# A change to a kernel

A Trainium2 kernel in raw Bass. Each change is traced through the code before it is run; then its result is given, and at the end why.

## The inputs

From the reference program:

~~~python
kernel_name = 'mk_flamingo_gated_d2_seqx_r8_5a30d8'
~~~

The reference program's inputs, by name, type and shape:

~~~text
x: float32 [4, 256, 256]
ctx_2048: float32 [4, 256, 256]
g_xattn: float32 [2]
g_ffn: float32 [2]
L0_xattn_Wq: float32 [256, 256]
L0_xattn_bq: float32 [256]
L0_xattn_Wkv: float32 [256, 512]
L0_xattn_bkv: float32 [512]
L0_xattn_Wp: float32 [256, 256]
L0_xattn_bp: float32 [256]
L0_ffn_router_weight: float32 [32, 256]
L0_ffn_e_bias: float32 [32]
L0_ffn_Wg: float32 [32, 176, 256]
L0_ffn_Wu: float32 [32, 176, 256]
L0_ffn_Wd: float32 [32, 256, 176]
L0_ffn_sWg: float32 [352, 256]
L0_ffn_sWu: float32 [352, 256]
L0_ffn_sWd: float32 [256, 352]
L1_ffn_gate_w: float32 [256, 32]
L1_ffn_wg: float32 [32, 256, 96]
L1_ffn_wu: float32 [32, 256, 96]
L1_ffn_wd: float32 [32, 96, 256]
L1_ffn_sg: float32 [256, 192]
L1_ffn_su: float32 [256, 192]
L1_ffn_sd: float32 [192, 256]
~~~

## The kernel

This version passes the check below. Parts that the changes do not touch are left out, as marked.

~~~python
from contextlib import ExitStack
import concourse.bass as bass
from concourse import mybir
F32 = mybir.dt.float32
F32R = mybir.dt.float32r
F16 = mybir.dt.float16
BF16 = mybir.dt.bfloat16
ALU = mybir.AluOpType
ACT = mybir.ActivationFunctionType
AX = mybir.AxisListType
P = 128
T = 1024
NT = T // P
D = 256
KD = D // P
BANK = 512
NH = T // BANK
HEADS0, HD0 = 16, 16
Q_PARTS = (0, 0, 0, 1, 1, 1, 2, 2)
# ... lines 20 to 25 stand in the diff
SMIN = 1e-8
BATCH, SEQ = 4, 256
HEADS1, HD1 = 8, 32
EXPERTS = 32
ROWS = P // EXPERTS
GROUPS, GTOP = 8, 4
BIG = 3.0e38
EPS = 1e-5
RING = 4
class Chain:
    def __init__(self, engine, done):
        self.engine, self.done, self.count = engine, done, 0
    def __call__(self, instruction):
        self.count += 1
        instruction.then_inc(self.done, 1)
        self.engine.wait_ge(self.done, self.count)
def build(nc, a, dbg=None):
    ctx = ExitStack()
    with ctx:
# ... lines 45 to 51 left out
        def bank16(b, dt):
            return bank(b).bitcast(dt)
# ... lines 54 to 56 left out
        ctxT = sb("ctxT", [P, KD, T])
        actT_hi = sb("actT_hi", [P, KD, T], F32R)
        actT_lo = sb("actT_lo", [P, KD, T], F32R)
        wp_raw = sb("wp_raw", [P, KD, D])
        wp_hi = sb("wp_hi", [P, KD, D], F32R)
        wp_lo = sb("wp_lo", [P, KD, D], F32R)
        rw_raw = sb("rw_raw", [P, 2, KD, EXPERTS])
        rw_hi = sb("rw_hi", [P, 2, KD, EXPERTS], F32R)
        rw_lo = sb("rw_lo", [P, 2, KD, EXPERTS], F32R)
        bp_b = sb("bp_b", [P, D])
        eb_b = sb("eb_b", [P, EXPERTS])
        gates = sb("gates", [P, 4])
        tgate = sb("tgate", [P, 4])
        ident = sb("ident", [P, P])
        ident16 = sb("ident16", [P, P], F16)
        identb = sb("identb", [P, P], BF16)
        sv = sb("sv", [P, KD])
        out_scale = sb("out_scale", [P, KD])
        v16 = sb("v16", [P, NT, D], BF16)
        osb = sb("osb", [P, NT, D])
        stats = sb("stats", [P, NT, 6])
        mv = sb("mv", [P, NT, 2])
        rstd = sb("rstd", [P, NT])
        half = sb("half", [P, NT])
        comb_p = sb("comb_p", [P, T])
# ... lines 82 to 98 stand in the diff
            wkv_hi = sb("wkv_hi", [P, KD, 2 * D], F32R, prep)
            wkv_lo = sb("wkv_lo", [P, KD, 2 * D], F32R, prep)
            bq_b = sb("bq_b", [P, D], F32, prep)
            bk_b = sb("bk_b", [P, D], F32, prep)
            bv_c = sb("bv_c", [P, KD], F32, prep)
            tok = sb("tok", [P, NT, D], F32, prep)
            tok2 = sb("tok2", [P, NT, D], F32, prep)
            q_rows = sb("q_rows", [P, NT * HEADS0, PAIRS, HD0], BF16, prep)
            amax = sb("amax", [P, NT * HEADS0], F32, prep)
            step_of = sb("step_of", [P, NT * HEADS0], F32, prep)
# ... lines 109 to 115 stand in the diff
        nmax = sb("nmax", [P, 2])
        esum = sb("esum", [P, HEADS0, NT])
        rden = sb("rden", [P, 2, NT])
        wraw = sb("wraw", [P, RING, 3 * D])
        whi = sb("whi", [P, RING, 3 * D], F32R)
        wlo = sb("wlo", [P, RING, 3 * D], F32R)
        h_hi = sb("h_hi", [P, 2, T], F32R)
        h_lo = sb("h_lo", [P, 2, T], F32R)
        kspace = kflat.bitcast(F32)
        qspace = qstack[:, :, :].rearrange("p a n -> p (a n)").bitcast(F32)
        taken = {"k": 0, "q": 0}
        def view(which, n):
            space, at = (kspace, taken["k"]) if which == "k" else (qspace, taken["q"])
            taken[which] = at + n
            return space[:, at:at + n]
        s_g = view("k", T)
        u_c = view("k", T)
        h_f = view("k", T)
        yT = view("k", KD * T).rearrange("p (k t) -> p k t", k=KD)
# ... lines 135 to 160 left out
        def norm_stats(dve, step, src, done):
            for t in range(NT):
                step(dve.bn_stats(stats[:, t, :], src[:, t, :])) if t == NT - 1 else \
                    dve.bn_stats(stats[:, t, :], src[:, t, :])
            for t in range(NT):
                last = dve.bn_aggr(mv[:, t, :], stats[:, t, :])
            last.then_inc(done, 1)
        def norm_rstd(pool, step, stats_ready, done):
            pool.wait_ge(stats_ready, 1)
            step(pool.tensor_scalar(rstd[:, :], mv[:, :, 1], 1.0, EPS, ALU.mult, ALU.add))
            pool.tensor_tensor(rstd[:, :], rstd[:, :], half[:, :], ALU.pow).then_inc(done, 1)
        def norm_apply(dve, rstd_ready, done):
            dve.wait_ge(rstd_ready, 1)
            for t in range(NT):
                dve.tensor_scalar(xn[:, t, :], x[:, t, :], mv[:, t, 0:1], rstd[:, t:t + 1],
                                  ALU.subtract, ALU.mult).then_inc(done, 1)
        c1 = {n: sem("c1_" + n) for n in (
            "dve", "pool", "act", "ident", "wkv_hi", "wkv_lo", "wq_hi", "wq_lo", "ctx_hi", "ctx_lo", "stats",
# ... lines 179 to 185 stand in the diff
        by_head = "p t (h d) -> p (t h) d"
        tokh = tok[:, :, :].rearrange(by_head, h=HEADS0)
        tokh2 = tok2[:, :, :].rearrange(by_head, h=HEADS0)
        def over_dims(v):
            return v.unsqueeze(2).to_broadcast([P, NT * HEADS0, HD0])
        def stack_out(copy, i):
            dst = (kstack, qstack)[i // HEADS0]
            return copy(dst[:, i % HEADS0, :], bank16(6 + i % 2, BF16))
        with nc.Block() as block:
            @block.sync
            def _(sp):
                for k in range(KD):
                    sp.dma_start(ctxT[:, k, :], a["ctxT"][k * P:(k + 1) * P, :]).then_inc(ld["ctxT"], 16)
                sp.dma_start(x[:, :, :], a["x"].rearrange("(n p) d -> p n d", p=P)).then_inc(ld["x"], 16)
                sp.dma_start(wq_raw, a["Wq"].rearrange("(k p) n -> p k n", p=P)).then_inc(ld["wq"], 16)
                sp.dma_start(ctok[:, :, :], a["ctx"].rearrange("(n p) d -> p n d", p=P)).then_inc(ld["ctok"], 16)
                sp.dma_start(wp_raw[:, :, :], a["Wp"].rearrange("(k p) n -> p k n", p=P)).then_inc(ld["wp"], 16)
                sp.dma_start(rw_raw[:, :, :, :], a["rw"].rearrange("l (k p) n -> p l k n", p=P)).then_inc(ld["rw"], 16)
            @block.gpsimd
            def _(pool):
                step = Chain(pool, c1["pool"])
                pool.memset(half[:, :], -0.5)
                step(pool.memset(ident[:, :], 0.0))
                step(pool.affine_select(out=ident[:, :], in_=ident[:, :], compare_op=ALU.not_equal, fill=1.0,
                                        base=0, pattern=[[-1, P]], channel_multiplier=1))
                pool.tensor_copy(ident16[:, :], ident[:, :]).then_inc(c1["ident"], 1)
                pool.tensor_copy(identb[:, :], ident[:, :]).then_inc(c1["ident"], 1)
                pool.wait_ge(c1["wkv_hi"], 1)
                pool.tensor_tensor(wkv_lo[:, :, :], wkv_raw, wkv_hi[:, :, :].bitcast(F32),
                                   ALU.subtract).then_inc(c1["wkv_lo"], 1)
                norm_rstd(pool, step, c1["stats"], c1["rstd"])
# ... lines 217 to 235 stand in the diff
                act.dma_start(bk_b[:, :], a["bk"].partition_broadcast(P)).then_inc(ld["b"], 16)
                act.dma_start(bv_c[:, :], a["bv"]).then_inc(ld["b"], 16)
                act.dma_start(bq_b[:, :], a["bq"].partition_broadcast(P)).then_inc(ld["b"], 16)
                act.dma_start(bp_b[:, :], a["bp"].partition_broadcast(P)).then_inc(ld["b"], 16)
                act.dma_start(eb_b[:, :], a["e_bias"].partition_broadcast(P)).then_inc(ld["b"], 16)
                act.dma_start(gates[:, 0:2], a["g_xattn"].partition_broadcast(P)).then_inc(ld["g"], 16)
                act.dma_start(gates[:, 2:4], a["g_ffn"].partition_broadcast(P)).then_inc(ld["g"], 16)
                act.wait_ge(ld["wkv"], 16)
                act.activation(wkv_hi[:, :, :], wkv_raw, ACT.Copy).then_inc(c1["wkv_hi"], 1)
                act.wait_ge(ld["ctxT"], 32)
                for k in range(KD):
                    act.activation(actT_hi[:, k, :], ctxT[:, k, :], ACT.Copy).then_inc(c1["ctx_hi"], 1)
                act.wait_ge(ld["wq"], 16)
                act.activation(wq_hi[:, :, :], wq_raw, ACT.Copy).then_inc(c1["wq_hi"], 1)
                act.wait_ge(ld["g"], 32)
                act.activation(tgate[:, :], gates[:, :], ACT.Tanh)
                act.wait_ge(ld["b"], 80)
                for c in range(KD):
                    for n in range(NH):
                        u = c * NH + n
                        act.wait_ge(c1["v_ps"], u + 1)
                        act.activation(vT[:, c, n * BANK:(n + 1) * BANK], bank(2 + u % 2), ACT.Identity,
                                       bias=bv_c[:, c:c + 1]).then_inc(c1["v_sb"], 1)
                for k in range(KD):
                    for n in range(NH):
                        u = k * NH + n
                        act.wait_ge(c1["x_ps"], u + 1)
                        act.activation(actT_hi[:, k, n * BANK:(n + 1) * BANK], bank(4 + u % 2),
                                       ACT.Copy).then_inc(c1["x_hi"], 1)
                act.wait_ge(c1["k_hat"], 1)
                act.activation(k_rows[:, :, 0, :], tokh, ACT.Copy).then_inc(c1["k_high"], 1)
                act.wait_ge(ld["wp"], 16)
                act.activation(wp_hi[:, :, :], wp_raw[:, :, :], ACT.Copy).then_inc(c1["late"], 1)
                act.wait_ge(ld["rw"], 16)
# ... lines 270 to 292 stand in the diff
                for k in range(KD):
                    dve.wait_ge(c1["ctx_hi"], k + 1)
                    dve.tensor_tensor(actT_lo[:, k, :], ctxT[:, k, :], actT_hi[:, k, :].bitcast(F32),
                                      ALU.subtract).then_inc(c1["ctx_lo"], 1)
                dve.wait_ge(ld["x"], 16)
                norm_stats(dve, step, x, c1["stats"])
                dve.wait_ge(ld["b"], 80)
                def evacuate(u, ps, sb_, bias_b):
                    dve.wait_ge(ps, u + 1)
                    dve.tensor_tensor(tok[:, 2 * u:2 * u + 2, :],
# ... lines 303 to 309 stand in the diff
                    step(dve.tensor_scalar(step_of[:, :], amax[:, :], 1.0 / QMAX, SMIN, ALU.mult, ALU.max))
                    step(dve.reciprocal(inv[:, :], step_of[:, :]))
                    if scale != 1.0:
                        step(dve.tensor_scalar(inv[:, :], inv[:, :], scale, None, ALU.mult))
# ... lines 314 to 322 stand in the diff
                for u in range(2):
                    evacuate(u, c1["k_ps"], c1["k_sb"], bk_b)
                norm_apply(dve, c1["rstd"], c1["xn"])
                for u in range(2, NT // 2):
                    evacuate(u, c1["k_ps"], c1["k_sb"], bk_b)
                dve.wait_ge(c1["k_sb"], NT // 2)
                for k in range(KD):
                    for n in range(NH):
                        u = k * NH + n
                        dve.wait_ge(c1["x_hi"], u + 1)
# ... lines 333 to 348 stand in the diff
                def stacks(first, last):
                    for i in range(first, last):
# ... lines 351 to 364 stand in the diff
                    for u in range(NT // 2):
                        if u >= 2:
                            pe.wait_ge(sb_, u - 1)
                        for j in range(2):
                            tt = slice((2 * u + j) * P, (2 * u + j + 1) * P)
                            for k in range(KD):
                                last = mm3(pe, bank(u % 2)[:, j * D:(j + 1) * D], actT_hi[:, k, tt],
                                           actT_lo[:, k, tt], w_hi[:, k, 0:D], w_lo[:, k, 0:D],
                                           start=k == 0, stop=k == KD - 1)
                        last.then_inc(ps, 1)
                pe.wait_ge(c1["wkv_lo"], 1)
                pe.wait_ge(c1["ctx_lo"], KD)
                project_tokens(wkv_hi, wkv_lo, c1["k_ps"], c1["k_sb"])
                for c in range(KD):
                    for n in range(NH):
                        u = c * NH + n
                        if u >= 2:
                            pe.wait_ge(c1["v_sb"], u - 1)
                        cols = slice(D + c * P, D + (c + 1) * P)
                        cut = slice(n * BANK, (n + 1) * BANK)
                        for k in range(KD):
                            last = mm3(pe, bank(2 + u % 2), wkv_hi[:, k, cols], wkv_lo[:, k, cols],
                                       actT_hi[:, k, cut], actT_lo[:, k, cut], start=k == 0, stop=k == KD - 1)
                        last.then_inc(c1["v_ps"], 1)
                pe.wait_ge(c1["ident"], 2)
                pe.wait_ge(c1["xn"], NT)
                for k in range(KD):
                    for n in range(NH):
                        u = k * NH + n
                        if u >= 2:
                            pe.wait_ge(c1["x_lo"], u - 1)
                        for j in range(BANK // P):
                            last = pe.transpose(bank(4 + u % 2)[:, j * P:(j + 1) * P],
                                                xn[:, n * (BANK // P) + j, k * P:(k + 1) * P], ident[:, :])
                        last.then_inc(c1["x_ps"], 1)
# ... lines 400 to 414 stand in the diff
                pe.wait_ge(c1["vi"], 1)
                for c in range(KD):
                    for t in range(NT):
                        last = pe.transpose(bank16(2 + c, BF16)[:, t * P:(t + 1) * P],
                                            viT[:, c, t * P:(t + 1) * P], identb[:, :])
# ... lines 420 to 425 stand in the diff
        if dbg == 1:
# ... lines 427 to 433 stand in the diff
            body(0, True, False)
            with engine.Fori(1, turns - 1) as turn:
                body(turn, False, False)
            body(turns - 1, False, True)
        wt = {layer: [sem(f"w_ld{layer}_{i}") for i in range(RING)] for layer in range(2)}
        TILES = {0: a["wffn0"].shape[0], 1: a["wffn1"].shape[0]}
        with nc.Block() as block:
            @block.sync
            def _(sp):
                for j in range(RING):
                    sp.dma_start(wraw[:, j, :], a["wffn0"][j]).then_inc(wt[0][j], 16)
            @block.tensor
            def _(pe):
                def scores(s, head):
                    s_now, u = s
                    z = 2 * (u % 2)
                    for n in range(NH):
                        last = pe.matmul(bank(z + n),
                                         qstack[:, :, :].rearrange("p a n -> p (a n)")[:, bass.ds(s_now * P, P)],
                                         kflat[:, bass.ds(head * T + n * BANK, BANK)],
                                         start=True, stop=True)
                    last.then_inc(c2["scores"], 1)
                def attend(turn, u):
                    s = turn * TURN + u
                    pe.wait_ge(c2["pT_act"], s + 1)
                    pe.wait_ge(c2["pT_dve"], s + 1)
                    head, qt = turn * 2 + u // NT, u % NT
                    for k in range(NT):
                        last = pe.matmul(bank(6 + (u // NT) % 2)[:, qt * HD0:(qt + 1) * HD0], pT[:, u % 2, k, :],
                                         v16[:, k, bass.ds(head * HD0, HD0)], start=k == 0, stop=k == NT - 1)
                    last.then_inc(c2["out_ps"], 1)
                def body(turn, first, last_turn):
                    for u in range(TURN):
                        s = turn * TURN + u
                        if first and u == 0:
                            for v in range(2):
                                scores((v, v), 0)
                        if not (last_turn and u >= TURN - 2):
                            pe.wait_ge(c2["exp"], s + 1)
                            scores((s + 2, u), turn * 2 + (u + 2) // NT)
                        pe.wait_ge(c2["p16"], s + 1)
# ... lines 475 to 481 stand in the diff
                        if not (first and u == 0):
                            if (u - 1) % NT == 0 and not first:
                                pe.wait_ge(c2["out_sb"], turn * 2 + (u - 1) // NT - 1)
                            attend(turn, u - 1)
                    if last_turn:
                        attend(turn, TURN - 1)
                in_turns(pe, HEADS0 // 2, body)
            @block.scalar
            def _(act):
                def copy_out(turn, u):
                    act.wait_ge(c2["pT_a"], turn * TURN + u + 1)
                    act.activation(pT[:, u % 2, 0:ACT_TILES, :],
                                   bank16(4, F16)[:, 0:ACT_TILES * P].rearrange("p (k q) -> p k q", q=P),
                                   ACT.Copy, bias=-LIFT).then_inc(c2["pT_act"], 1)
                def body(turn, first, last_turn):
                    for u in range(TURN):
# ... lines 498 to 508 left out
                in_turns(act, HEADS0 // 2, body)
            @block.vector
            def _(dve):
                def copy_out(turn, u):
                    dve.wait_ge(c2["pT_d"], turn * TURN + u + 1)
                    dve.tensor_scalar(pT[:, u % 2, ACT_TILES:NT, :],
                                      bank16(5, F16)[:, 0:(NT - ACT_TILES) * P].rearrange("p (k q) -> p k q", q=P),
                                      LIFT, None, ALU.subtract).then_inc(c2["pT_dve"], 1)
# ... lines 517 to 521 left out
                def head_out(turn, n):
# ... lines 523 to 525 left out
                    dve.tensor_tensor(osb[:, :, bass.ds(head * HD0, HD0)],
                                      bank(6 + n % 2)[:, 0:NT * HD0].rearrange("p (t d) -> p t d", t=NT),
                                      rden[:, n % 2, :].unsqueeze(2).to_broadcast([P, NT, HD0]),
                                      ALU.mult).then_inc(c2["out_sb"], 1)
# ... lines 530 to 547 left out
                in_turns(dve, HEADS0 // 2, body)
            @block.gpsimd
            def _(pool):
                def body(turn, first, last_turn):
                    for u in range(TURN):
# ... lines 553 to 557 left out
                        pool.tensor_scalar(p16[:, u % 2, :], e[:, u % 2, :], PMAX, LIFT, ALU.mult,
                                           ALU.add).then_inc(c2["p16"], 1)
                in_turns(pool, HEADS0 // 2, body)
        if dbg == 2:
            return
        def transposed(pe, src, ps, freed):
            for k in range(KD):
                for n in range(NH):
# ... lines 566 to 568 left out
                    for j in range(BANK // P):
                        last = pe.transpose(bank(4 + u % 2)[:, j * P:(j + 1) * P],
                                            src[:, n * (BANK // P) + j, k * P:(k + 1) * P], ident[:, :])
                    last.then_inc(ps, 1)
        def split_hi(act, ps, done, scale=None):
            for k in range(KD):
                for n in range(NH):
                    u = k * NH + n
                    act.wait_ge(ps, u + 1)
                    act.activation(actT_hi[:, k, n * BANK:(n + 1) * BANK], bank(4 + u % 2), ACT.Copy,
                                   scale=scale[:, k:k + 1] if scale is not None else 1.0).then_inc(done, 1)
        def split_lo(dve, hi_done, done, scale=None):
            for k in range(KD):
                for n in range(NH):
                    u = k * NH + n
                    cut = slice(n * BANK, (n + 1) * BANK)
                    dve.wait_ge(hi_done, u + 1)
                    if scale is None:
                        last = dve.tensor_tensor(actT_lo[:, k, cut], bank(4 + u % 2), actT_hi[:, k, cut].bitcast(F32),
                                                 ALU.subtract)
                    else:
                        last = dve.scalar_tensor_tensor(actT_lo[:, k, cut], bank(4 + u % 2), scale[:, k:k + 1],
                                                        actT_hi[:, k, cut].bitcast(F32), ALU.mult, ALU.subtract)
                    last.then_inc(done, 1)
        def router_product(pe, layer, out_bank, done):
            for t in range(NT):
                for k in range(KD):
                    tt = slice(t * P, (t + 1) * P)
                    last = mm3(pe, bank(out_bank)[:, t * EXPERTS:(t + 1) * EXPERTS], actT_hi[:, k, tt], actT_lo[:, k, tt],
                               rw_hi[:, layer, k, :], rw_lo[:, layer, k, :], start=k == 0, stop=k == KD - 1)
            last.then_inc(done, 1)
        def pick(dve, step, values, found, marked):
            for t in range(NT):
                last = dve.max(found[:, t, :], values[:, t, :])
            step(last)
            for t in range(NT):
                last = dve.match_replace(marked[:, t, :], found[:, t, :], values[:, t, :], -BIG)
            step(last)
        def combine(dve, step, scale, done):
            step(dve.tensor_tensor(chosen, chosen, score, ALU.mult))
            step(dve.tensor_reduce(den, chosen, AX.X, ALU.add))
            step(dve.tensor_scalar(den, den, 1e-20, None, ALU.add))
            step(dve.reciprocal(den, den))
            step(dve.tensor_tensor(chosen, chosen, den.unsqueeze(2).to_broadcast([P, NT, EXPERTS]), ALU.mult))
            dve.tensor_scalar(comb4, chosen.unsqueeze(3).to_broadcast([P, NT, EXPERTS, ROWS]), scale, None,
                              ALU.mult).then_inc(done, 1)
        def route0(dve, step, scores_ready, done):
            step(dve.memset(gpad[:, :, GROUPS:GROUPS + 4], BIG))
            dve.wait_ge(scores_ready, 1)
            step(dve.tensor_tensor(sfc, score, eb_b[:, :].unsqueeze(1).to_broadcast([P, NT, EXPERTS]), ALU.add))
# ... lines 619 to 629 left out
            step(dve.tensor_tensor(gpad[:, :, 0:GROUPS], t1, t2, ALU.add))
            pick(dve, step, gpad, top8, gout)
            step(dve.tensor_tensor(gmask, gout[:, :, 0:GROUPS], gpad[:, :, 0:GROUPS], ALU.not_equal))
            step(dve.tensor_tensor(chosen.rearrange("p t (g i) -> p (t g) i", g=GROUPS),
                                   sfc.rearrange("p t (g i) -> p (t g) i", g=GROUPS),
                                   gmask.rearrange("p t g -> p (t g)").unsqueeze(2).to_broadcast([P, NT * GROUPS, 4]),
                                   ALU.mult))
# ... lines 637 to 646 left out
        def combine_transposed(pe, ready, done):
            pe.wait_ge(ready, 1)
            flat = comb4.rearrange("p t e r -> p t (e r)")
            for t in range(NT):
                last = pe.transpose(bank(2 + t // 4)[:, (t % 4) * P:(t % 4 + 1) * P], flat[:, t, :], ident[:, :])
            last.then_inc(done, 1)
        def normalize_and_route(layer, name):
            c = {n: sem(f"{name}_{n}") for n in ("dve", "pool", "stats", "rstd", "xn", "x_ps", "x_hi", "x_lo", "route_ps",
                                                 "score", "comb", "comb_ps")}
            with nc.Block() as block:
# ... lines 657 to 660 left out
                def _(act):
# ... lines 662 to 666 left out
                    act.activation(comb_p[:, :], bank(2, 2), ACT.Copy)
# ... lines 668 to 681 left out
        def experts(layer, name):
# ... lines 683 to 697 left out
            with nc.Block() as block:
                @block.sync
                def _(sp):
                    def load(j, slot):
                        at = j if peeled(j) else sp.snap(j)
                        sp.wait_ge(c["w_lo"], j - RING + 1)
                        sp.dma_start(wraw[:, slot, :], weights[bass.ds(at, 1)].rearrange("a p n -> (a p) n")).then_inc(w_ld[slot], 16)
# ... lines 705 to 710 left out
                def _(pool):
                    def body(j, i, turn, _):
                        pool.wait_ge(c["w_hi"], j + 1)
                        pool.tensor_tensor(wlo[:, i, :], wraw[:, i, :], whi[:, i, :].bitcast(F32),
                                           ALU.subtract).then_inc(c["w_lo"], 1)
                    in_loop(pool, body)
                @block.scalar
                def _(act):
                    def weights_hi(j, i, n):
# ... lines 720 to 722 left out
                        act.activation(whi[:, i, :], wraw[:, i, :], ACT.Copy).then_inc(c["w_hi"], 1)
                    def body(j, i, turn, _):
                        for n in range(NH):
                            cut = slice(n * BANK, (n + 1) * BANK)
# ... lines 727 to 730 left out
                        for n in range(NH):
                            cut = slice(n * BANK, (n + 1) * BANK)
                            act.wait_ge(c["h"], j * NH + n + 1)
                            act.activation(h_hi[:, i % 2, cut], h_f[:, cut], ACT.Copy).then_inc(c["h_hi"], 1)
# ... lines 735 to 741 left out
                def _(dve):
                    def body(j, i, turn, is_routed):
                        for n in range(NH):
                            cut = slice(n * BANK, (n + 1) * BANK)
# ... lines 746 to 748 left out
                            if is_routed:
                                dve.tensor_tensor(u_c[:, cut], bank(6 + n), comb_p[:, cut], ALU.mult).then_inc(c["uc"], 1)
# ... lines 751 to 756 left out
                            dve.tensor_tensor(h_f[:, cut], s_g[:, cut], u_c[:, cut], ALU.mult).then_inc(c["h"], 1)
                        for n in range(NH):
                            cut = slice(n * BANK, (n + 1) * BANK)
                            dve.wait_ge(c["h_hi"], j * NH + n + 1)
                            dve.tensor_tensor(h_lo[:, i % 2, cut], h_f[:, cut], h_hi[:, i % 2, cut].bitcast(F32),
                                              ALU.subtract).then_inc(c["h_lo"], 1)
                    in_loop(dve, body)
                @block.tensor
                def _(pe):
                    def gate_up(j, i):
                        pe.wait_ge(c["w_lo"], j + 1)
                        for n in range(NH):
                            cut = slice(n * BANK, (n + 1) * BANK)
                            for half_, b, read, made in ((0, 4, "silu", "g_ps"), (1, 6, "uc", "u_ps")):
                                if not (peeled(j) and j == 0):
                                    pe.wait_ge(c[read], (j - 1) * NH + n + 1)
                                for k in range(KD):
                                    at = (k * 2 + half_) * P
                                    last = mm3(pe, bank(b + n), whi[:, i, at:at + P], wlo[:, i, at:at + P],
                                               actT_hi[:, k, cut], actT_lo[:, k, cut], start=k == 0, stop=k == KD - 1)
                                last.then_inc(c[made], 1)
                    def down(j, i):
                        first = peeled(j) and j == 0
                        final = peeled(j) and j == tiles - 1
                        for n in range(NH):
                            cut = slice(n * BANK, (n + 1) * BANK)
                            pe.wait_ge(c["h_lo"], j * NH + n + 1)
                            for k in range(KD):
                                at = 2 * D + k * P
                                last = mm3(pe, bank(2 * k + n), whi[:, i, at:at + P], wlo[:, i, at:at + P],
# ... lines 787 to 795 left out
        def expert_sum(name):
            c = {n: sem(f"{name}_{n}") for n in ("y_a", "y_d", "t_ps", "x")}
            def on_act(act):
                act.activation(yT[:, 0, :], bank(0, 2), ACT.Copy).then_inc(c["y_a"], 1)
            def on_dve(dve, gate):
                dve.tensor_copy(yT[:, 1, :], bank(2, 2)).then_inc(c["y_d"], 1)
                for q in range(NT // 2):
                    dve.wait_ge(c["t_ps"], q + 1)
                    dve.scalar_tensor_tensor(x[:, 2 * q:2 * q + 2, :], bank(4 + q).rearrange("p (t n) -> p t n", t=2),
                                             tgate[:, gate:gate + 1], x[:, 2 * q:2 * q + 2, :],
                                             ALU.mult, ALU.add).then_inc(c["x"], 1)
# ... lines 807 to 818 left out
        with nc.Block() as block:
# ... lines 820 to 823 left out
            def _(pe):
                transposed(pe, osb, c3["o_ps"], c3["o_lo"])
                pe.wait_ge(c3["o_lo"], KD * NH)
                for u in range(NT // 2):
                    for j in range(2):
                        tt = slice((2 * u + j) * P, (2 * u + j + 1) * P)
                        for k in range(KD):
                            last = mm3(pe, bank(u)[:, j * D:(j + 1) * D], actT_hi[:, k, tt], actT_lo[:, k, tt],
                                       wp_hi[:, k, :], wp_lo[:, k, :], start=k == 0, stop=k == KD - 1)
                    last.then_inc(c3["y_ps"], 1)
            @block.vector
            def _(dve):
                split_lo(dve, c3["o_hi"], c3["o_lo"], out_scale)
                for u in range(NT // 2):
                    two = slice(2 * u, 2 * u + 2)
                    dve.wait_ge(c3["y_ps"], u + 1)
                    dve.tensor_tensor(xn[:, two, :], bank(u).rearrange("p (t n) -> p t n", t=2),
                                      bp_b[:, :].unsqueeze(1).to_broadcast([P, 2, D]), ALU.add).then_inc(c3["y"], 1)
                    dve.wait_ge(c3["y"], u + 1)
                    dve.scalar_tensor_tensor(x[:, two, :], xn[:, two, :], tgate[:, 0:1], x[:, two, :], ALU.mult, ALU.add)
# ... lines 844 to 857 left out
        with nc.Block() as block:
# ... lines 859 to 876 left out
            def _(act):
                sum_act(act)
                def copy_out(turn, u):
                    act.wait_ge(c6["pT_ps"], turn * TURN1 + u + 1)
                    act.activation(a1pT[:, u % 2, :, :], bank(2 + u % 2).rearrange("p (k m) -> p k m", k=2),
                                   ACT.Copy).then_inc(c6["pT"], 1)
                def body(turn, first, last_turn):
                    for u in range(TURN1):
# ... lines 885 to 888 left out
                        for m in range(2):
                            last = act.activation(a1p[:, u % 2, m, :], bank(u % 2)[:, m * D:(m + 1) * D], ACT.Exp,
                                                  bias=a1nb[:, u % 2, m:m + 1], scale=SCALE1,
# ... lines 892 to 899 left out
            def _(dve):
# ... lines 901 to 905 left out
                def normalize(turn, u):
# ... lines 907 to 910 left out
                    for m in range(2):
                        last = dve.tensor_scalar(a1p[:, u % 2, m, :], a1p[:, u % 2, m, :], a1rs[:, u % 2, m:m + 1], None,
                                                 ALU.mult)
                    last.then_inc(c6["p"], 1)
                def tile_out(turn, n):
# ... lines 916 to 918 left out
                    dve.scalar_tensor_tensor(xt, bank(4 + n % 2)[:, 0:D], tgate[:, 1:2], xt, ALU.mult,
                                             ALU.add).then_inc(c6["x"], 1)
                def body(turn, first, last_turn):
                    for u in range(TURN1):
# ... lines 923 to 927 left out
                        dve.tensor_scalar(a1nb[:, u % 2, :], a1mx[:, u % 2, :], -SCALE1, None, ALU.mult).then_inc(c6["bias"], 1)
# ... lines 929 to 937 left out
            def _(pe):
                sum_pe(pe)
                def scores(turn, u):
# ... lines 941 to 943 left out
                    rows = slice(j * HD1, (j + 1) * HD1)
                    for m in range(2):
                        last = pe.matmul(bank(u % 2)[:, m * D:(m + 1) * D], a1q[rows, slot, m * P:(m + 1) * P],
                                         a1k[rows, slot, :], start=True, stop=True)
                    last.then_inc(c6["scores"], 1)
                def attend(turn, u):
                    slot, j = u // PER_TILE % 2, u % PER_TILE
                    pe.wait_ge(c6["pT"], turn * TURN1 + u + 1)
                    cols = slice(j * HD1, (j + 1) * HD1)
# ... lines 953 to 1009 left out
def _expert_tiles(gate, up, down, s_gate, s_up, s_down):
# ... lines 1011 to 1015 left out
    rows = down.reshape(e_, j, ROWS, d).transpose(1, 0, 2, 3).reshape(j * P, d)
# ... lines 1017 to 1019 left out
    r = np.concatenate([rows, s_down, np.zeros((pad, d), gate.dtype)], 0)
# ... lines 1021 to 1024 left out
def _arrays(inp):
    import numpy as np
    i = {k: np.asarray(v) for k, v in inp.items()}
    x = i["x"].reshape(T, D)
    c = i["ctx_2048"].reshape(T, D)
    return {
        "x": np.ascontiguousarray(x), "ctx": np.ascontiguousarray(c), "ctxT": np.ascontiguousarray(c.T),
        "g_xattn": i["g_xattn"], "g_ffn": i["g_ffn"],
        "Wq": i["L0_xattn_Wq"], "bq": i["L0_xattn_bq"], "Wkv": i["L0_xattn_Wkv"], "bk": i["L0_xattn_bkv"][:D],
        "bv": np.ascontiguousarray(i["L0_xattn_bkv"][D:].reshape(KD, P).T),
        "Wp": i["L0_xattn_Wp"], "bp": i["L0_xattn_bp"], "e_bias": i["L0_ffn_e_bias"],
        "rw": np.ascontiguousarray(np.stack([i["L0_ffn_router_weight"].T, i["L1_ffn_gate_w"]])),
        "wffn0": _expert_tiles(i["L0_ffn_Wg"].transpose(0, 2, 1), i["L0_ffn_Wu"].transpose(0, 2, 1),
                               i["L0_ffn_Wd"].transpose(0, 2, 1), i["L0_ffn_sWg"].T, i["L0_ffn_sWu"].T,
                               i["L0_ffn_sWd"].T),
# ... lines 1040 to 1042 left out
def kernel(**inputs):
# ... lines 1044 to 1050 left out
    dram["out"] = nc.dram_tensor("out", (T, D), F32, kind="ExternalOutput").ap()
# ... lines 1052 to 1054 left out
~~~

## The check

Each version is built for the chip and then run in the instruction-level simulator with its race detector on. The run must end, and the outputs must be finite and agree with the reference within bounds. A version can fail by a data race, a semaphore race, a deadlock, NaN or inf, wrong values, a read of memory that it has not written, or a refusal by the build. The simulator fills memory that was never written with NaN and refuses most reads of bytes that still belong to an earlier tile. The race detector takes semaphore waits and drains, with what follows from them, as order. Queue order serves between TensorE's matmuls and transposes, except in the row-tile case below; on another engine it does not order a compute instruction's write after an earlier compute instruction's read, whatever the distance. It also counts as data races, when nothing orders them, two engines on one PSUM bank and 32-partition quadrant, reads included; two matmuls from different row tiles of one tiling mode into one bank and quadrant; and two Pool instructions in which different Q7 cores both read or both write the same 16 partitions, the cores being counted from each operand's start partition. A wait on an engine's compute instruction covers its earlier compute instructions. Most reads of SBUF or PSUM bytes last written under another tensor's name are refused, padding included.

## Change 1, to the kernel above

~~~diff
--- before.py
+++ after.py
@@ -20,6 +20,7 @@
 K_PARTS = (0, 1, 2, 0, 1, 2, 0, 1)
 PAIRS = len(Q_PARTS)
 assert PAIRS * HD0 == P
+K_SLOTS = 5
 ROUND = 1.5 * 2.0 ** 23
 LIFT = 1024.0
 QMAX, PMAX = 127.0, 255.0
@@ -82,17 +83,18 @@
         qstack = sb("qstack", [P, HEADS0, T], BF16)
         kstack = sb("kstack", [P, HEADS0, T], BF16)
         kflat = kstack[:, :, :].rearrange("p a n -> p (a n)")
-        KEEP = 7
-        at = [KEEP * T]
-        def in_kstack(n, dt):
+        qflat = qstack[:, :, :].rearrange("p a n -> p (a n)")
+        at = {"k": 0, "q": 0}
+        def in_stack(which, n, dt):
             size = n * (2 if dt == F32 else 1)
-            at[0] += size
-            return kflat[:, at[0] - size:at[0]].bitcast(dt)
-        wkv_raw = in_kstack(KD * 2 * D, F32).rearrange("p (k n) -> p k n", k=KD)
-        wq_raw = in_kstack(KD * D, F32).rearrange("p (k n) -> p k n", k=KD)
-        vT = in_kstack(KD * T, F32).rearrange("p (k t) -> p k t", k=KD)
-        viT = in_kstack(KD * T, BF16).rearrange("p (k t) -> p k t", k=KD)
-        assert at[0] <= HEADS0 * T
+            at[which] += size
+            return (kflat if which == "k" else qflat)[:, at[which] - size:at[which]].bitcast(dt)
+        wkv_raw = in_stack("k", KD * 2 * D, F32).rearrange("p (k n) -> p k n", k=KD)
+        wq_raw = in_stack("k", KD * D, F32).rearrange("p (k n) -> p k n", k=KD)
+        vT = in_stack("q", KD * T, F32).rearrange("p (k t) -> p k t", k=KD)
+        viT = in_stack("q", KD * T, BF16).rearrange("p (k t) -> p k t", k=KD)
+        k_rows = in_stack("q", NT * HEADS0 * K_SLOTS * HD0, BF16).rearrange("p (x r d) -> p x r d", r=K_SLOTS, d=HD0)
+        assert max(at.values()) <= HEADS0 * T
         with ExitStack() as prep:
             wq_hi = sb("wq_hi", [P, KD, D], F32R, prep)
             wq_lo = sb("wq_lo", [P, KD, D], F32R, prep)
@@ -109,7 +111,6 @@
             inv = sb("inv", [P, NT * HEADS0], F32, prep)
             vmax = sb("vmax", [P, KD], F32, prep)
             vinv = sb("vinv", [P, KD], F32, prep)
-        k_rows = qstack[:, :, :].rearrange("p a n -> p (a n)").rearrange("p (x r d) -> p x r d", r=PAIRS, d=HD0)
         e = sb("e", [P, 2, T])
         p16 = sb("p16", [P, 2, T], F16)
         pT = sb("pT", [P, 2, NT, P], BF16)
@@ -179,7 +180,8 @@
             "rstd", "xn", "k_ps", "k_sb", "v_ps", "v_sb", "x_ps", "x_hi", "x_lo", "q_ps", "q_sb",
             "k_hat", "k_high", "k_rest", "k_mid", "k_low", "k_rows", "q_hat", "q_high", "q_rest", "q_mid", "q_low",
             "q_rows", "st_ps", "st_a", "st_d", "vi", "vt_ps", "v16", "late")}
-        STACK_ON_ACT = [i % 5 in (0, 2, 4) for i in range(2 * HEADS0)]
+        FIRST_ACT, FIRST_DVE = 7, 13
+        STACK_ON_ACT = [i < FIRST_ACT or i >= FIRST_DVE and i % 5 in (0, 2) for i in range(2 * HEADS0)]
         def stack_copied(i):
             mine = STACK_ON_ACT[i]
             return c1["st_a" if mine else "st_d"], sum(1 for v in STACK_ON_ACT[:i + 1] if v == mine)
@@ -217,19 +219,17 @@
                 pool.wait_ge(c1["wq_hi"], 1)
                 pool.tensor_tensor(wq_lo[:, :, :], wq_raw, wq_hi[:, :, :].bitcast(F32),
                                    ALU.subtract).then_inc(c1["wq_lo"], 1)
-                pool.wait_ge(c1["k_high"], 1)
-                pool.wait_ge(c1["k_mid"], 1)
-                pool.tensor_copy(k_rows[:, :, 3:5, :], k_rows[:, :, 0:2, :])
-                pool.tensor_copy(k_rows[:, :, 6:8, :], k_rows[:, :, 0:2, :]).then_inc(c1["k_rows"], 1)
-                pool.wait_ge(c1["late"], 2)
-                pool.tensor_tensor(wp_lo[:, :, :], wp_raw[:, :, :], wp_hi[:, :, :].bitcast(F32), ALU.subtract)
-                pool.tensor_tensor(rw_lo[:, :, :, :], rw_raw[:, :, :, :], rw_hi[:, :, :, :].bitcast(F32), ALU.subtract)
-                pool.wait_ge(c1["q_high"], 1)
-                pool.tensor_copy(q_rows[:, :, 1:3, :], q_rows[:, :, 0, :].unsqueeze(2).to_broadcast(
-                    [P, NT * HEADS0, 2, HD0])).then_inc(c1["q_rows"], 1)
-                pool.wait_ge(c1["q_mid"], 1)
-                pool.tensor_copy(q_rows[:, :, 4:6, :], q_rows[:, :, 3, :].unsqueeze(2).to_broadcast(
-                    [P, NT * HEADS0, 2, HD0])).then_inc(c1["q_rows"], 1)
+                for rows, waits, src, dst in ((k_rows, "k_high", 0, (3,)), (k_rows, "k_mid", 1, (4,)),
+                                              (q_rows, "q_high", 0, (1, 2)), (q_rows, "q_mid", 3, (4, 5))):
+                    if waits == "q_high":
+                        pool.wait_ge(c1["late"], 2)
+                        pool.tensor_tensor(wp_lo[:, :, :], wp_raw[:, :, :], wp_hi[:, :, :].bitcast(F32), ALU.subtract)
+                        pool.tensor_tensor(rw_lo[:, :, :, :], rw_raw[:, :, :, :], rw_hi[:, :, :, :].bitcast(F32),
+                                           ALU.subtract)
+                    pool.wait_ge(c1[waits], 1)
+                    for d in dst:
+                        last = pool.tensor_scalar(rows[:, :, d, :], rows[:, :, src, :], 1.0, None, ALU.mult)
+                    last.then_inc(c1["k_rows" if rows is k_rows else "q_rows"], 1)
             @block.scalar
             def _(act):
                 act.dma_start(wkv_raw, a["Wkv"].rearrange("(k p) n -> p k n", p=P)).then_inc(ld["wkv"], 16)
@@ -270,23 +270,17 @@
                 act.activation(rw_hi[:, :, :, :], rw_raw[:, :, :, :], ACT.Copy).then_inc(c1["late"], 1)
                 act.wait_ge(c1["k_rest"], 1)
                 act.activation(k_rows[:, :, 1, :], tokh2, ACT.Copy).then_inc(c1["k_mid"], 1)
-                act.wait_ge(c1["k_low"], 1)
-                act.activation(k_rows[:, :, 5, :], k_rows[:, :, 2, :], ACT.Copy).then_inc(c1["k_rows"], 1)
                 def stacks(first, last):
                     for i in range(first, last):
                         if STACK_ON_ACT[i]:
                             act.wait_ge(c1["st_ps"], i + 1)
                             stack_out(lambda o, p_: act.activation(o, p_, ACT.Copy), i).then_inc(c1["st_a"], 1)
-                stacks(0, KEEP)
+                stacks(0, FIRST_ACT)
                 act.wait_ge(c1["q_hat"], 1)
                 act.activation(q_rows[:, :, 0, :], tokh, ACT.Copy).then_inc(c1["q_high"], 1)
                 act.wait_ge(c1["q_rest"], 1)
                 act.activation(q_rows[:, :, 3, :], tokh2, ACT.Copy).then_inc(c1["q_mid"], 1)
-                act.wait_ge(c1["v16"], KD)
-                stacks(KEEP, HEADS0)
-                act.wait_ge(c1["q_low"], 1)
-                act.activation(q_rows[:, :, 7, :], q_rows[:, :, 6, :], ACT.Copy).then_inc(c1["q_rows"], 1)
-                stacks(HEADS0, 2 * HEADS0)
+                stacks(FIRST_ACT, 2 * HEADS0)
             @block.vector
             def _(dve):
                 step = Chain(dve, c1["dve"])
@@ -303,7 +297,7 @@
                                       bank(u % 2).rearrange("p (t n) -> p t n", t=2),
                                       bias_b[:, :].unsqueeze(1).to_broadcast([P, 2, D]),
                                       ALU.add).then_inc(sb_, 1)
-                def quantize(scale, parts, name):
+                def quantize(scale, name):
                     step(dve.tensor_reduce(amax[:, :], tokh, AX.X, ALU.max, apply_absolute_value=True))
                     if scale != 1.0:
                         step(dve.tensor_scalar(amax[:, :], amax[:, :], scale, None, ALU.mult))
@@ -314,9 +308,10 @@
                     step(dve.tensor_tensor(tokh2, tokh, over_dims(inv[:, :]), ALU.mult))
                     step(dve.tensor_scalar(tokh2, tokh2, ROUND, ROUND, ALU.add, ALU.subtract))
                     dve.tensor_tensor(tokh, tokh2, over_dims(step_of[:, :]), ALU.mult).then_inc(c1[name + "_hat"], 1)
-                def lower_parts(rows, mid, low, name):
+                def rest(rows, name):
                     dve.wait_ge(c1[name + "_high"], 1)
                     dve.tensor_tensor(tokh2, tokh, rows[:, :, 0, :], ALU.subtract).then_inc(c1[name + "_rest"], 1)
+                def lowest(rows, mid, low, name):
                     dve.wait_ge(c1[name + "_mid"], 1)
                     dve.tensor_tensor(rows[:, :, low, :], tokh2, rows[:, :, mid, :],
                                       ALU.subtract).then_inc(c1[name + "_low"], 1)
@@ -333,16 +328,18 @@
                         cut = slice(n * BANK, (n + 1) * BANK)
                         dve.tensor_tensor(actT_lo[:, k, cut], bank(4 + u % 2), actT_hi[:, k, cut].bitcast(F32),
                                           ALU.subtract).then_inc(c1["x_lo"], 1)
-                quantize(1.0, None, "k")
-                lower_parts(k_rows, 1, 2, "k")
+                quantize(1.0, "k")
                 dve.wait_ge(c1["v_sb"], KD * NH)
                 step(dve.tensor_reduce(vmax[:, :], vT, AX.X, ALU.max, apply_absolute_value=True))
+                rest(k_rows, "k")
                 step(dve.tensor_scalar(sv[:, :], vmax[:, :], 1.0 / QMAX, SMIN, ALU.mult, ALU.max))
                 step(dve.reciprocal(vinv[:, :], sv[:, :]))
                 for c in range(KD):
-                    step(dve.tensor_scalar(vT[:, c, :], vT[:, c, :], vinv[:, c:c + 1], ROUND, ALU.mult, ALU.add))
+                    last = dve.tensor_scalar(vT[:, c, :], vT[:, c, :], vinv[:, c:c + 1], ROUND, ALU.mult, ALU.add)
+                step(last)
+                lowest(k_rows, 1, 2, "k")
+                dve.tensor_scalar(viT, vT, ROUND, None, ALU.subtract).then_inc(c1["vi"], 1)
                 dve.tensor_scalar(out_scale[:, :], sv[:, :], 1.0 / PMAX, None, ALU.mult)
-                dve.tensor_scalar(viT, vT, ROUND, None, ALU.subtract).then_inc(c1["vi"], 1)
                 for u in range(NT // 2):
                     evacuate(u, c1["q_ps"], c1["q_sb"], bq_b)
                 dve.wait_ge(c1["q_sb"], NT // 2)
@@ -351,14 +348,18 @@
                         if not STACK_ON_ACT[i]:
                             dve.wait_ge(c1["st_ps"], i + 1)
                             stack_out(dve.tensor_copy, i).then_inc(c1["st_d"], 1)
-                quantize(HD0 ** -0.5, None, "q")
-                stacks(0, KEEP)
-                lower_parts(q_rows, 3, 6, "q")
+                quantize(HD0 ** -0.5, "q")
+                stacks(0, FIRST_ACT + 3)
+                rest(q_rows, "q")
+                stacks(FIRST_ACT + 3, FIRST_DVE)
+                lowest(q_rows, 3, 6, "q")
+                dve.wait_ge(c1["q_low"], 1)
+                dve.tensor_copy(q_rows[:, :, 7, :], q_rows[:, :, 6, :]).then_inc(c1["q_rows"], 1)
                 for c in range(KD):
                     dve.wait_ge(c1["vt_ps"], c + 1)
                     dve.tensor_copy(v16[:, :, c * P:(c + 1) * P],
                                     bank16(2 + c, BF16).rearrange("p (t n) -> p t n", t=NT)).then_inc(c1["v16"], 1)
-                stacks(KEEP, 2 * HEADS0)
+                stacks(FIRST_DVE, 2 * HEADS0)
             @block.tensor
             def _(pe):
                 def project_tokens(w_hi, w_lo, ps, sb_):
@@ -400,15 +401,23 @@
                 def stack(i):
                     if i >= 2:
                         pe.wait_ge(*stack_copied(i - 2))
-                    rows = (k_rows, q_rows[:, :, :, :])[i // HEADS0].rearrange("p (t h) r d -> p t h (r d)", h=HEADS0)
+                    is_q, h = divmod(i, HEADS0)
+                    flat = (k_rows, q_rows[:, :, :, :])[is_q].rearrange("p (t h) r d -> p t h (r d)", h=HEADS0)
+                    into = bank16(6 + i % 2, BF16)
                     for t in range(NT):
-                        last = pe.transpose(bank16(6 + i % 2, BF16)[:, t * P:(t + 1) * P],
-                                            rows[:, t, i % HEADS0, :], identb[:, :])
+                        at_ = slice(t * P, (t + 1) * P)
+                        if is_q:
+                            last = pe.transpose(into[:, at_], flat[:, t, h, :], identb[:, :])
+                        else:
+                            for side in range(2):
+                                last = pe.transpose(into[side * P // 2:(side + 1) * P // 2, at_],
+                                                    flat[:, t, h, side * HD0:side * HD0 + P // 2], identb[:, :])
                     last.then_inc(c1["st_ps"], 1)
                 pe.wait_ge(c1["x_lo"], KD * NH)
                 pe.wait_ge(c1["wq_lo"], 1)
                 pe.wait_ge(c1["k_sb"], NT // 2)
                 project_tokens(wq_hi, wq_lo, c1["q_ps"], c1["q_sb"])
+                pe.wait_ge(c1["k_low"], 1)
                 pe.wait_ge(c1["k_rows"], 2)
                 for i in range(2):
                     stack(i)
@@ -420,6 +429,7 @@
                     last.then_inc(c1["vt_ps"], 1)
                 for i in range(2, HEADS0):
                     stack(i)
+                pe.wait_ge(c1["v16"], KD)
                 pe.wait_ge(c1["q_rows"], 3)
                 for i in range(HEADS0, 2 * HEADS0):
                     stack(i)
@@ -427,7 +437,7 @@
             return
         TURN = 2 * NT
         ACT_TILES = 3
-        PARTS = (range(ACT_TILES), range(ACT_TILES, NT))
+        TILES_OF = (range(ACT_TILES), range(ACT_TILES, NT))
         c2 = {n: sem("c2_" + n) for n in (
             "pool_go", "max", "rden", "scores", "exp", "p16", "pT_a", "pT_d", "pT_act", "pT_dve", "out_ps", "out_sb", "wraw")}
         def in_turns(engine, turns, body):
@@ -475,7 +485,7 @@
                         for part, made, read in ((0, "pT_a", "pT_act"), (1, "pT_d", "pT_dve")):
                             if not (first and u == 0):
                                 pe.wait_ge(c2[read], s)
-                            for n, k in enumerate(PARTS[part]):
+                            for n, k in enumerate(TILES_OF[part]):
                                 done = pe.transpose(bank16(4 + part, F16)[:, n * P:(n + 1) * P],
                                                     p16[:, u % 2, k * P:(k + 1) * P], ident16[:, :])
                             done.then_inc(c2[made], 1)
~~~

### Trace

1. The diff, in order.
   - `K_SLOTS = 5` is added.
   - `in_kstack` becomes `in_stack`. `wkv_raw` and `wq_raw` stay in kstack; `vT`, `viT` and a five-slot `k_rows` go into qstack. The old eight-slot `k_rows` line goes.
   - `STACK_ON_ACT` gets a new split (7, 13).
   - Pool: the copies become a loop of `tensor_scalar`, raising `k_rows` and `q_rows`.
   - ACT: the slot-5 and slot-7 copies and the `v16` and `q_low` waits go; the stack ranges change.
   - DVE: `lower_parts` splits into `rest` and `lowest`; the order around `vT`, `viT` and `out_scale` changes; a slot-7 copy is added.
   - PE: K stacks become two 64-column transposes per tile; waits on `k_low` and `v16` are added.
   - `PARTS` is renamed `TILES_OF`.

2. Space in the overlays, in bf16 elements. In "k", `wkv_raw` takes 2*512*2 = 2048 and `wq_raw` 1024, so 0..3071, which is heads 0 to 2. In "q", `vT` takes 4096 (0..4095), `viT` 2048 (4096..6143), and `k_rows` 8*16*5*16 = 10240 (6144..16383). The sum is exactly 16384 = HEADS0*T, so the assert holds. The views are disjoint and share one tensor name. `at` is rebound only as a local inside later functions.

3. Does five-slot `k_rows` give K_PARTS? The slots are high, mid, low, high, mid. Side 0 takes elements 0..63, slots 0..3: parts 0,1,2,0. Side 1 takes 16..79, slots 1..4: parts 1,2,0,1. Together they make 0,1,2,0,1,2,0,1, which equals `K_PARTS`.

4. Is the half transpose legal? The input is [128, 64], the identity [128, 128], the output [64, 128] at partition 0 or 64. By the Trainium skill on TensorE, the column tile follows the output's start partition, and 64 is an allowed start. Both halves contract over all 128 rows, so they share a row tile; they differ in column tile, which may share a bank. Each run is 128 bf16, an even count on a 4-byte boundary, so the 2-byte transpose pairing puts every element at its address. Eight tiles times two sides fill 128 partitions by 2 KiB before `st_ps` rises.

5. Who writes each `k_rows` slot before PE reads? ACT writes 0 (`k_high`) and 1 (`k_mid`). DVE writes 2 (`k_low`). Pool writes 3 after `k_high` and 4 after `k_mid`, one `k_rows` increment each. PE waits `k_low` 1 and `k_rows` 2; Pool is now the only incrementer, so 2 means both. ACT's writes follow through Pool.

6. The `q_rows` slots: ACT 0 and 3; Pool 1,2 after `q_high` and 4,5 after `q_mid`; DVE 6 and, after `wait_ge(c1["q_low"], 1)`, 7. Increments are Pool 2 plus DVE 1, and `wait_ge(c1["q_rows"], 3)` takes the full total, so no subset can meet it. In the `q_high` entry only the second of two Pool writes increments, which covers the first. Multiplying bf16 by 1.0 is exact, and all operands are SBUF starting at partition 0, so each Q7 core stays on its own partitions.

7. Does kstack get overwritten while `wkv_raw` or `wq_raw` is live, now that KEEP is gone? The copy of stack 0 waits `st_ps` 1. PE raised that after `wkv_lo` and `wq_lo`, both Pool's last reads; those followed ACT's `wkv_hi` and `wq_hi`. Heads 0 to 2 are free by then.

8. Does qstack get overwritten early? Stack 16 (head 0, over `vT`) waits `st_ps` 17, which follows PE's wait on `vi`; `vi` is raised by the last read of `vT`. Heads 4 and 5 lie over `viT`, read by PE transposes issued before stack 2, and TensorE completes matmuls in order. Heads 6 to 15 lie over `k_rows`. Its PE reads precede `st_ps` 17. DVE's reads are covered by `k_low`, Pool's by `k_rows`. ACT's lost `v16` wait guarded only the old kstack place.

9. DVE order with `rest` moved. `rest` waits `k_high`; the `vmax` step before it covers the hat's write of `tok`. The two `vT` scalings now run without a wait between them, but touch separate halves, and `step(last)` covers both before `viT` reads. `lowest` reads `tokh2`, covered by those steps and `k_mid`. Could q's `evacuate` overwrite `tok` while `rest` still reads it? ACT waits `k_rest` before raising `k_mid`, and DVE waits `k_mid` in `lowest`: ordered. `tokh2` is next written in `quantize`, after chained waits that cover `lowest`. `out_scale` reads the stepped `sv`; nothing printed in this block reads it.

10. Stack ownership: ACT has 0-6, 15, 17, 20, 22, 25, 27, 30; DVE the rest. First trips: PE does stacks 0 and 1, waits `vi`, does the v transposes, then stack 2 waits `st_a` 1, which ACT raises. PE reaches stack 8 after ACT's copy of 6. ACT then waits `q_hat`.

11. Is `q_hat` reachable? q projection precedes the stacks on PE; its `q_sb` waits need DVE past `viT`, which needs `k_mid` from ACT before its stacks. DVE then raises `q_hat` and copies 7, 8, 9; stack 9 needs 7 copied (`st_d` 1). `rest` waits `q_high`, which ACT gives after stack 6 and `q_hat`. DVE copies 10 to 12, then waits `q_mid`, given after `q_rest`.

12. The last K trips: PE stack 15 waits for copy 13. DVE reaches that after `lowest`, slot 7 and `v16`, whose `vt_ps` was raised long before. ACT copies 15. PE then waits `v16` 2 and `q_rows` 3; Pool's path needs `late` 2, `q_high` and `q_mid`, all past. The final stack 31 waits copy 29 on DVE. No cycle appears.

13. PSUM: banks 6 and 7 alternate, and stack i waits copy i-2, so no reader shares a bank with PE's write. Banks 2 and 3 are rewritten by v transposes after `vi`, which follows `v_sb`. DVE's `v16` reads have no other user of those banks in this block, and PE now waits `v16` before the q stacks.

14. The rename: the printed use in phase 2 is changed. Lines left out are unseen, so any other use of the old name is not judged.

15. Weighing: no fault was found. The riskiest access is the q-stack copy over `vT`, `viT` and `k_rows` in qstack; `pe.wait_ge(c1["vi"], 1)` with the `st_ps` waits closes it. The half transposes into partitions 64..127 carry the remaining doubt, over builder rules. The forecast is that the version passes.

Verdict before the run: it passes the check (chance of passing: 87 in 100).

### Result

The version passed the check.

## Why change 1 passed

A near version deadlocked:

~~~text
DeadlockException: Deadlock detected!
simulate(): machine quiescent with 68 timeline(s) still parked — deadlock:
  core 0 I-140: parked on SemWait { wait: SyncWait { sync_type: semaphore, id: 143, ant_name: Some("c1_st_ps"), wait_mode: sem_ge_imm, wait_value: Some(5), wait_reg: None }, receive_overhead_ns: 8 }
  core 0 I-281: parked on SemWait { wait: SyncWait { sync_type: semaphore, id: 138, ant_name: Some("c1_q_high"), wait_mode: sem_ge_imm, wait_value: Some(1), wait_reg: None }, receive_overhead_ns: 7 }
[cut]
~~~

From that version to this one (the hunks that bear on the fault; one other is left out):

~~~diff
--- before.py
+++ after.py
@@ -181,9 +181,9 @@
             "k_hat", "k_high", "k_rest", "k_mid", "k_low", "k_rows", "q_hat", "q_high", "q_rest", "q_mid", "q_low",
             "q_rows", "st_ps", "st_a", "st_d", "vi", "vt_ps", "v16", "late")}
-        STACK_ON_ACT = [i % 5 in (0, 2, 4) for i in range(2 * HEADS0)]
+        FIRST_ACT, FIRST_DVE = 7, 13
+        STACK_ON_ACT = [i < FIRST_ACT or i >= FIRST_DVE and i % 5 in (0, 2) for i in range(2 * HEADS0)]
         def stack_copied(i):
             mine = STACK_ON_ACT[i]
             return c1["st_a" if mine else "st_d"], sum(1 for v in STACK_ON_ACT[:i + 1] if v == mine)
-        Q_AFTER = 8
         by_head = "p t (h d) -> p (t h) d"
         tokh = tok[:, :, :].rearrange(by_head, h=HEADS0)
@@ -276,10 +276,10 @@
                             act.wait_ge(c1["st_ps"], i + 1)
                             stack_out(lambda o, p_: act.activation(o, p_, ACT.Copy), i).then_inc(c1["st_a"], 1)
-                stacks(0, Q_AFTER)
+                stacks(0, FIRST_ACT)
                 act.wait_ge(c1["q_hat"], 1)
                 act.activation(q_rows[:, :, 0, :], tokh, ACT.Copy).then_inc(c1["q_high"], 1)
                 act.wait_ge(c1["q_rest"], 1)
                 act.activation(q_rows[:, :, 3, :], tokh2, ACT.Copy).then_inc(c1["q_mid"], 1)
-                stacks(Q_AFTER, 2 * HEADS0)
+                stacks(FIRST_ACT, 2 * HEADS0)
             @block.vector
             def _(dve):
@@ -309,7 +309,8 @@
                     step(dve.tensor_scalar(tokh2, tokh2, ROUND, ROUND, ALU.add, ALU.subtract))
                     dve.tensor_tensor(tokh, tokh2, over_dims(step_of[:, :]), ALU.mult).then_inc(c1[name + "_hat"], 1)
-                def lower_parts(rows, mid, low, name):
+                def rest(rows, name):
                     dve.wait_ge(c1[name + "_high"], 1)
                     dve.tensor_tensor(tokh2, tokh, rows[:, :, 0, :], ALU.subtract).then_inc(c1[name + "_rest"], 1)
+                def lowest(rows, mid, low, name):
                     dve.wait_ge(c1[name + "_mid"], 1)
                     dve.tensor_tensor(rows[:, :, low, :], tokh2, rows[:, :, mid, :],
@@ -347,5 +350,8 @@
                             stack_out(dve.tensor_copy, i).then_inc(c1["st_d"], 1)
                 quantize(HD0 ** -0.5, "q")
-                lower_parts(q_rows, 3, 6, "q")
+                stacks(0, FIRST_ACT + 3)
+                rest(q_rows, "q")
+                stacks(FIRST_ACT + 3, FIRST_DVE)
+                lowest(q_rows, 3, 6, "q")
                 dve.wait_ge(c1["q_low"], 1)
                 dve.tensor_copy(q_rows[:, :, 7, :], q_rows[:, :, 6, :]).then_inc(c1["q_rows"], 1)
@@ -354,5 +360,5 @@
                     dve.tensor_copy(v16[:, :, c * P:(c + 1) * P],
                                     bank16(2 + c, BF16).rearrange("p (t n) -> p t n", t=NT)).then_inc(c1["v16"], 1)
-                stacks(0, 2 * HEADS0)
+                stacks(FIRST_DVE, 2 * HEADS0)
             @block.tensor
             def _(pe):
~~~

The place most likely to break is the three-way order of ACT, DVE and PE around the K stacks. `pe.wait_ge(*stack_copied(i - 2))` holds PE until stack i-2 has left its bank.

In the near version ACT owned 0, 2, 4, 5 and 7 of the first eight. DVE ran `lower_parts(q_rows, 3, 6, "q")`, which waits `q_high`, before any copy. PE finished stacks 0 to 2, so `st_ps` stood at 3. Stack 3 needed DVE's copy of 1. ACT, after copies 0 and 2, waited for stack 4, which is the message's `c1_st_ps` wait value 5. `q_high` comes only after ACT's `stacks(0, Q_AFTER)`. The message's `c1_q_high` wait is likely DVE's; Pool waits there too, and the list is cut.

Here `i < FIRST_ACT` gives 0 to 6 to ACT, so PE reaches stack 8 without a DVE stack copy and ACT goes on to `q_hat`. DVE copies 7, 8 and 9 before `rest(q_rows, "q")`, and 10 to 12 before `lowest`. No wait in this ring depends on a later copy. The rule comes from the code's waits, each engine running its own stream in order.

The trace in hindsight. The forecast was right. Steps 10 to 12 decided it: ownership 0-6, 15, 17, 20, 22, 25, 27, 30 recounts correctly, stack 9 does need copy 7 (`st_d` 1), and stack 31 waits copy 29 on DVE.

One false phrase is in step 13: "no other user of those banks in this block". The V projection writes `bank(2 + u % 2)` and ACT reads it; both precede `vi`, as the step's own earlier sentence implies.

The sums of step 2 hold: 4096 + 2048 + 10240 = 16384. Step 15 ranks the qstack overlay as riskiest, while the near run points to copy ownership, which steps 10 to 12 had closed. The pass settles the doubt over half transposes into partitions 64..127 for build and simulator; a chip is not run. Step 14 leaves the left-out lines unjudged.

To carry over. When PSUM evacuations through two alternating banks are split between engines, list which engine owns each copy and check that neither engine waits on the other's later work before a copy that the producer still needs.
